# A change to a kernel

A Trainium2 kernel in Tile for eight cores. Each change is traced through the code before it is run; then its result is given, and at the end why.

## The inputs

From the reference program:

~~~python
kernel_name = 'mk_macaron_d1_jaxref_r8_591c04'
~~~

The reference program's inputs, by name, type and shape, before any split over the cores:

~~~text
L0_attn_x: bfloat16 [4, 512, 128]
L0_attn_Wa: bfloat16 [128, 16]
L0_attn_ba: bfloat16 [16]
L0_attn_We: bfloat16 [128, 16]
L0_attn_be: bfloat16 [16]
L0_attn_Wi: bfloat16 [128, 128]
L0_attn_Wo: bfloat16 [128, 128]
L0_attn_Wv: bfloat16 [128, 128]
L0_attn_Wout: bfloat16 [128, 128]
L0_attn_chi: bfloat16 [16]
L0_attn_beta_p: bfloat16 [16]
L0_attn_iv_p: bfloat16 [16]
L0_attn_ov_p: bfloat16 [16]
L0_ffn_gate_w: bfloat16 [128, 8]
L0_ffn_Wg: bfloat16 [8, 128, 256]
L0_ffn_Wu: bfloat16 [8, 128, 256]
L0_ffn_Wd: bfloat16 [8, 256, 128]
~~~

## The kernel

This version passes the check below.

~~~python
from contextlib import ExitStack
import ml_dtypes
import numpy as np
import concourse.bass as bass
import concourse.tile as tile
from concourse import mybir
from concourse.libnrt import (
    PhysicalAddress,
    get_dma_mask_from_physical,
    logical_to_physical_core_id,
    TRN2_NUM_CORES_PER_NODE as NODE,
)
BF = mybir.dt.bfloat16
F16 = mybir.dt.float16
F32 = mybir.dt.float32
ALU = mybir.AluOpType
AF = mybir.ActivationFunctionType
AX = mybir.AxisListType.X
N_ROUNDS = 5
STEP = [16.0 ** -(r + 1) for r in range(N_ROUNDS)]
SAFE = 64.0
def input_shard_spec():
    return {"L0_attn_x": (("core_a", "core_b"), None, None)}
def _consts():
    p = np.arange(128)
    j = p % 16
    c32 = np.zeros((128, 17), np.float32)
    c32[:, 0] = j * STEP[0]
    c32[p, 1 + p // 8] = 1.0
    c16 = np.zeros((128, 2, 128), np.float16)
    for i in p:
        c16[i, 0, i ^ 4] = -1.0 if i % 8 < 4 else 1.0
    c16[p, 1, p // 8] = 1.0
    cbf = np.zeros((128, 512 + 8 * N_ROUNDS), np.float32)
    for r in range(N_ROUNDS):
        for k in p[j > 0]:
            cbf[k, 512 + 8 * r + k // 16] = STEP[r]
        if r + 1 < N_ROUNDS:
            for k in p:
                for m in range(k - k % 16, k - k % 16 + 16):
                    first = -(m % 16) * STEP[1] if r == 0 else 15 * (m % 16) * STEP[r + 1]
                    cbf[k, 128 * r + m] = -STEP[r] if k % 16 else first
    return c32, c16, cbf.astype(ml_dtypes.bfloat16)
def kernel(tc, ins, outs):
    nc = tc.nc
    out = outs[0]
    V, S, T, G = nc.vector, nc.scalar, nc.tensor, nc.gpsimd
    ET = mybir.EngineType
    def route(arm, rank):
        node = arm.logical - arm.logical % 8
        pd = logical_to_physical_core_id((node + rank) % NODE, arm.node_id_4, trn_type="TRN2")
        pa = PhysicalAddress.from_phys(pd, node_id=arm.node_id_4)
        return pa, get_dma_mask_from_physical(arm.pa.phys, pd)
    def peer_send(cc, dst, src, sem):
        n = None
        for arm in tc.SwitchCoreId([ET.Pool], n=4 * NODE):
            pa, mask = route(arm, arm.logical % 8 ^ 1)
            k = bin(mask).count("1")
            assert n in (None, k)
            n = k
            cc.remote_dma(dst, src, remote_sem=sem, pid=pa.pnc, routing_id=pa.rid, dma_engine_mask=mask)
        cc.wait_inc(sem, n, acquire=[dst])
    c32_np, c16_np, cbf_np = _consts()
    c32_d = nc.inline_tensor(c32_np, name="c32")
    cbf_d = nc.inline_tensor(cbf_np, name="cbf")
    c16_d = nc.inline_tensor(c16_np, name="c16")
    with (
        tc.sbuf_pool(name="const", bufs=1) as cp,
        tc.sbuf_pool(name="work", bufs=1) as wp,
        tc.sbuf_pool(name="rot", bufs=3) as rp,
        tc.sbuf_pool(name="probs", bufs=8) as pp,
        tc.psum_pool(name="psB", bufs=1) as pB,
        tc.psum_pool(name="psM", bufs=2) as pM,
        ExitStack() as phase,
    ):
        wrm = cp.tile([128, 512], BF, name="wrm")
        V.memset(wrm[:], 0.0)
        xb = cp.tile([128, 4, 128], BF, name="xb")
        S.preload_act_table_set("natural_log_exp_and_others")
        onesb = cp.tile([128, 128], BF, name="onesb")
        G.memset(onesb[:], 1.0)
        idb = cp.tile([128, 128], BF, name="idb")
        G.affine_select(out=idb[:], in_=onesb[:], pattern=[[-1, 128]], compare_op=ALU.is_equal, fill=0.0,
                        base=0, channel_multiplier=1)
        id16 = cp.tile([128, 128], F16, name="id16")
        G.tensor_copy(id16[:], idb[:])
        id16 = id16[:]
        id32 = cp.tile([128, 128], F32, name="id32")
        G.tensor_copy(id32[:], idb[:])
        id32 = id32[:]
        for arm in tc.SwitchCoreId([ET.SP], n=4 * NODE):
            halves = ins["L0_attn_x"][0].rearrange("(h p c) d -> p h c d", h=2, c=2)
            if arm.logical % 2:
                halves = halves[:, ::-1]
            nc.sync.dma_start(out=xb[:].rearrange("p (h c) d -> p h c d", h=2), in_=halves)
        gwb = cp.tile([128, 8], BF, name="gwb")
        nc.sync.dma_start(out=gwb[:], in_=ins["L0_ffn_gate_w"][:, :])
        c32 = cp.tile([128, 17], F32, name="c32s")
        c16 = cp.tile([128, 2, 128], F16, name="c16s")
        cbf = cp.tile([128, 512 + 8 * N_ROUNDS], BF, name="cbfs")
        wg = cp.tile([128, 8, 256], BF, name="wg")
        wu = cp.tile([128, 8, 256], BF, name="wu")
        wd = cp.tile([128, 8, 2, 128], BF, name="wd")
        def load_experts(q):
            es = slice(4 * q, 4 * q + 4)
            nc.sync.dma_start(out=wg[:, es], in_=ins["L0_ffn_Wg"][es].rearrange("e d i -> d e i"))
            nc.sync.dma_start(out=wu[:, es], in_=ins["L0_ffn_Wu"][es].rearrange("e d i -> d e i"))
            nc.sync.dma_start(out=wd[:, es], in_=ins["L0_ffn_Wd"][es].rearrange("e (p h) d -> p e h d", h=2))
        load_experts(0)
        nc.scalar.dma_start(out=c32[:], in_=c32_d[:, :])
        nc.scalar.dma_start(out=c16[:], in_=c16_d[:, :, :])
        prm = cp.tile([128, 4], BF, name="prm")
        for i, nm in enumerate(["L0_attn_beta_p", "L0_attn_iv_p", "L0_attn_ov_p", "L0_attn_chi"]):
            src = ins[nm][:].unsqueeze(1).unsqueeze(2).to_broadcast([16, 8, 1])
            nc.sync.dma_start(out=prm[:, i : i + 1], in_=src)
        nc.sync.dma_start(out=cbf[:], in_=cbf_d[:, :])
        load_experts(1)
        wqk = cp.tile([128, 2, 128], BF, name="wqk")
        nc.sync.dma_start(out=wqk[:, 0], in_=ins["L0_attn_Wi"][:, :])
        nc.sync.dma_start(out=wqk[:, 1], in_=ins["L0_attn_Wo"][:, :])
        wv = cp.tile([128, 160], BF, name="wv")
        nc.sync.dma_start(out=wv[:, 0:128], in_=ins["L0_attn_Wv"][:, :])
        nc.sync.dma_start(out=wv[:, 128:144], in_=ins["L0_attn_We"][:, :])
        nc.sync.dma_start(out=wv[:, 144:160], in_=ins["L0_attn_Wa"][:, :])
        wo = cp.tile([128, 128], BF, name="wo")
        nc.sync.dma_start(out=wo[:], in_=ins["L0_attn_Wout"][:, :])
        bias = cp.tile([128, 32], BF, name="bias")
        nc.sync.dma_start(out=bias[:, 0:16], in_=ins["L0_attn_be"][:].unsqueeze(0).to_broadcast([128, 16]))
        nc.sync.dma_start(out=bias[:, 16:32], in_=ins["L0_attn_ba"][:].unsqueeze(0).to_broadcast([128, 16]))
        ones32 = cp.tile([16, 1], F32, name="ones32")
        G.memset(ones32[:], 1.0)
        cen = cp.tile([128, 2, 8], BF, name="cen")
        eps = cp.tile([128, 1], F32, name="eps")
        G.memset(eps[:], 1e-5)
        va = [wp.tile([128, 2, 16, 10], F16, name=f"va{i}") for i in range(2)]
        for i in range(2):
            G.memset(va[i][:, :, :, 9:10], 1.0)
        affo = wp.tile([128, 2, 8], F32, name="affo")
        xTo = wp.tile([128, 256], F16, name="xTo")
        gath = wp.tile([128, 8, 256], BF, name="gath")
        for q in range(4):
            V.memzero(gath[:, 2 * q : 2 * q + 2])
        with tc.collective(
            replica_groups=[list(range(8))],
            shared_outs=[affo[:], xTo[:], gath[:]],
            sems=5,
        ) as cc, tc.manual_schedule(engines={ET.PE, ET.Activation, ET.DVE, ET.Pool}):
            def warm(n, cols=256):
                if not n:
                    return
                wps = pB.tile([128, 512], F32, name="wps", tag="at")
                for _ in range(n):
                    T.matmul(wps[:, 0:cols], lhsT=wrm[:, 0:128], rhs=wrm[:, 0:cols], start=True, stop=True)
            def warm2(n, cols):
                wps = pM.tile([128, 512], F32, name="wps", tag="m")
                for _ in range(n):
                    T.matmul(wps[:, 0:cols], lhsT=wrm[:, 0:128], rhs=wrm[:, 0:cols], start=True, stop=True)
            warm(4, 512)
            def bf16_parts(x, nm):
                parts = [wp.tile([128, 2, 128], BF, name=f"part{i}" + nm) for i in range(2)]
                G.tensor_copy(parts[0][:], x[:])
                G.tensor_tensor(out=parts[1][:], in0=x[:], in1=parts[0][:], op=ALU.subtract)
                return parts
            def rstd(rs, mv):
                S.activation(out=rs, in_=mv, func=AF.Ln, bias=eps[:])
                S.activation(out=rs, in_=rs, func=AF.Exp, scale=-0.5)
            def ffn(pF, x, nt, nm, tail, pads, st=None, xt=None):
                full = nt == 4
                mv = wp.tile([128, nt, 2], F32, name="mv" + nm)
                rs = wp.tile([128, nt], F32, name="rs" + nm)
                n = nt // 2
                if full:
                    xt = wp.tile([128, nt, 128], BF, name="xt" + nm)
                    raws = [pool.tile([128, n, 128], BF, name="raw", tag=tag) for pool, tag in ((pM, "m"), (pB, "y"))]
                lg = pM.tile([128, 512], F32, name="m", tag="m")
                lgv = lg[:, 0 : 8 * nt].rearrange("p (t e) -> p t e", e=8)
                if full:
                    for g in range(2):
                        for t in range(n):
                            T.transpose(raws[g][:, t], x[:, n * g + t], idb[:])
                    st = wp.tile([128, nt, 6], F32, name="st" + nm)
                    for t in range(nt):
                        V.bn_stats(st[:, t], x[:, t])
                    for g in range(2):
                        S.copy(xt[:, n * g : n * g + n], raws[g][:])
                if full:
                    cps = pF.tile([128, 512], F32, name="cps", tag="gu0")
                    T.matmul(cps[:, 0:8], lhsT=onesb[:], rhs=gwb[:], start=True, stop=True)
                for t in range(n):
                    V.bn_aggr(mv[:, t], st[:, t])
                if full:
                    V.tensor_scalar(out=cen[:, 0], in0=cps[:, 0:8], scalar1=-1.0 / 128, scalar2=None, op0=ALU.mult)
                for t in range(n, nt):
                    V.bn_aggr(mv[:, t], st[:, t])
                if full:
                    V.scalar_tensor_tensor(out=cen[:, 1], in0=cps[:, 0:8], scalar=-1.0 / 128, in1=cen[:, 0],
                                           op0=ALU.mult, op1=ALU.subtract)
                warm(*pads[0])
                for t in range(nt):
                    for i, rhs in enumerate((gwb[:], cen[:, 0], cen[:, 1])):
                        T.matmul(lgv[:, t], lhsT=xt[:, t], rhs=rhs, start=(i == 0), stop=(i == 2))
                rstd(rs[:], mv[:, :, 1])
                warm(*pads[1])
                mx = wp.tile([128, nt], F32, name="mx" + nm)
                aff = wp.tile([128, nt, 8], F32, name="aff" + nm)
                rden = wp.tile([128, 4], F32, name="rden" + nm)
                z = wp.tile([128, nt, 8], F32, name="z" + nm)
                V.tensor_reduce(out=mx[:], in_=lgv, op=ALU.max, axis=AX)
                bc = lambda a: a.unsqueeze(2).to_broadcast([128, nt, 8])
                V.tensor_tensor(out=z[:], in0=lgv, in1=bc(mx[:]), op=ALU.subtract)
                if full:
                    V.tensor_tensor(out=z[:], in0=z[:], in1=bc(rs[:]), op=ALU.mult)
                    S.activation(out=aff[:], in_=z[:], func=AF.Exp)
                else:
                    for t in range(nt):
                        S.activation(out=aff[:, t], in_=z[:, t], func=AF.Exp, scale=rs[:, t : t + 1])
                    peer_send(cc, affo[:], aff[:], cc.sems[2])
                S.preload_act_table(AF.Silu)
                xn = wp.tile([128, 2, 128], F16, name="xn" + nm)
                xps = pM.tile([128, 2, 128], F16, name="m", tag="m")
                V.tensor_scalar(out=xn[:, 0], in0=x[:, 0], scalar1=mv[:, 0, 0:1], scalar2=rs[:, 0:1],
                                op0=ALU.subtract, op1=ALU.mult)
                T.transpose(xps[:, 0], xn[:, 0], id16)
                V.tensor_scalar(out=xn[:, 1], in0=x[:, 1], scalar1=mv[:, 1, 0:1], scalar2=rs[:, 1:2],
                                op0=ALU.subtract, op1=ALU.mult)
                T.transpose(xps[:, 1], xn[:, 1], id16)
                warm(*pads[2])
                x16 = wp.tile([128, 2, 128], F16, name="x16" + nm)
                rep = wp.tile([128, 4, 8, 16], F32, name="rep" + nm)
                def norm_rep(eng, src, q, n):
                    eng.tensor_tensor(out=rep[:, q : q + n], in0=src[:, :, 0:8].unsqueeze(3).to_broadcast([128, n, 8, 16]),
                                      in1=rden[:, q : q + n].unsqueeze(2).unsqueeze(3).to_broadcast([128, n, 8, 16]),
                                      op=ALU.mult)
                def norm(src, q, n):
                    if q:
                        V.tensor_copy(x16[:], xps[:])
                    V.tensor_reduce(out=rden[:, q : q + n], in_=src[:], op=ALU.add, axis=AX)
                    V.reciprocal(rden[:, q : q + n], rden[:, q : q + n])
                    if full:
                        V.tensor_copy(x16[:], xps[:])
                norm(aff, 0, nt)
                if full:
                    norm_rep(G, aff[:, 2:4], 2, 2)
                    norm_rep(V, aff[:, 0:2], 0, 2)
                else:
                    norm_rep(G, aff[:], 0, 2)
                    norm(affo, 2, 2)
                    norm_rep(V, affo[:], 2, 2)
                affn = wp.tile([128, 2, 8], F32, name="affn" + nm)
                affh = wp.tile([128, 2, 8], F32, name="affh" + nm)
                y = wp.tile([128, 2, 128, 4], F16, name="y" + nm)
                yw = [wp.tile([128, 2, 128, 2], F16, name=f"yw{q}" + nm) for q in range(2)]
                yw2 = wp.tile([128, 2, 2, 128], F16, name="yw2" + nm)
                yl = [wp.tile([128, 2, 128], F16, name=f"yl{q}" + nm) for q in range(2)]
                gus, yps, hs, sls = {}, {}, {}, {}
                def pe_gu(e, k):
                    if e > 7:
                        return
                    gus[e, k] = pF.tile([128, 2, 256], F32, name="gu", tag=f"gu{k}")
                    for hf in range(2):
                        T.matmul(gus[e, k][:, hf], lhsT=(wg, wu)[k][:, e, hf::2], rhs=x16[:].rearrange("p t n -> p (t n)"),
                                 start=True, stop=True)
                def silu(e):
                    if e > 7:
                        return
                    sls[e] = rp.tile([128, 2, 256], F16, name="sl")
                    S.activation(out=sls[e][:], in_=gus[e, 0][:], func=AF.Silu)
                def mul_h(e, q=slice(0, 2)):
                    if q.start == 0:
                        hs[e] = rp.tile([128, 2, 256], F16, name="h")
                    V.tensor_tensor(out=hs[e][:, q], in0=sls[e][:, q], in1=gus[e, 1][:, q], op=ALU.mult)
                def pe_y(e):
                    if e < 0:
                        return
                    if e % 2 == 0 or e == 7:
                        pool, tag = {0: (pB, "y"), 2: (pM, "m"), 4: (pB, "at"), 6: (pM, "m"), 7: (pF, "gu0")}[e]
                        yps[e] = pool.tile([128, 2, 2, 128], F32, name="yp", tag=tag)
                    yp = yps[e][:, 0] if e > 5 else yps[e - e % 2][:, e % 2]
                    for t in range(2):
                        for hf in range(2):
                            T.matmul(yp[:, t], lhsT=hs[e][:, hf, t * 128 : (t + 1) * 128], rhs=wd[:, e, hf],
                                     start=(hf == 0), stop=(hf == 1))
                def y_out(q, t):
                    S.copy(y[:, t, :, 2 * q : 2 * q + 2].rearrange("p d e -> p e d"), yps[2 * q][:, :, t])
                def y_weigh(eng, q, t):
                    eng.tensor_tensor(out=yw[q][:, t], in0=y[:, t, :, 2 * q : 2 * q + 2],
                                      in1=w16[:, t, 2 * q : 2 * q + 2].unsqueeze(1).to_broadcast([128, 128, 2]), op=ALU.mult)
                def y_scale(t, e):
                    S.activation(out=yw2[:, t, e - 4], in_=yps[4][:, e - 4, t], func=AF.Copy, scale=w[:, t, e : e + 1])
                def y_last(e):
                    V.tensor_tensor(out=yl[e - 6][:], in0=yps[e][:, 0],
                                    in1=w16[:, :, e : e + 1].to_broadcast([128, 2, 128]), op=ALU.mult)
                cnt = wp.tile([128, N_ROUNDS], F32, name="cnt" + nm)
                ind = wp.tile([128, N_ROUNDS], BF, name="ind" + nm)
                thr = wp.tile([128, N_ROUNDS], F32, name="thr" + nm)
                junk = [wp.tile([128, 512], BF, name=f"junk{i}" + nm) for i in range(2)]
                jt = pM.tile([128, 512], F32, name="m", tag="m")
                T.matmul(jt[:, 0:16], lhsT=wrm[:, 0:128], rhs=wrm[:, 0:16], start=True, stop=True)
                mthr, tb = jt[:, 0:1], jt[:, 8:16]
                def count(r):
                    if r == 0:
                        V.tensor_scalar(out=junk[0][:], in0=at[:], scalar1=c32[:, 0:1], scalar2=None, op0=ALU.is_ge, op1=ALU.add,
                                        accum_out=cnt[:, 0:1])
                    else:
                        S.activation(out=junk[1][:], in_=at[:], func=AF.Sign, bias=thr[:, r : r + 1], accum_out=cnt[:, r : r + 1])
                def update(r, mid=lambda: None):
                    V.tensor_scalar(out=ind[:, r : r + 1], in0=cnt[:, r : r + 1], scalar1=-257.0 if r else 127.5, scalar2=None,
                                    op0=ALU.is_ge)
                    if r + 1 < N_ROUNDS:
                        T.matmul(mthr, lhsT=cbf[:, 128 * r : 128 * r + 128], rhs=ind[:, r : r + 1], start=False, stop=True,
                                 skip_group_check=True)
                        mid()
                        V.tensor_copy(thr[:, r + 1 : r + 2], mthr)
                def sums(r):
                    T.matmul(tb, lhsT=ind[:, r : r + 1].to_broadcast([128, 128]), rhs=cbf[:, 512 + 8 * r : 520 + 8 * r],
                             start=False, stop=True, skip_group_check=True)
                w = wp.tile([128, 2, 8], F32, name="w" + nm)
                w16 = wp.tile([128, 2, 8], F16, name="w16" + nm)
                def weights():
                    V.tensor_tensor(out=w[:], in0=affn[:], in1=tb[:, 0:8].unsqueeze(1).to_broadcast([128, 2, 8]), op=ALU.is_ge)
                    G.tensor_tensor(out=w16[:], in0=w[:], in1=affh[:], op=ALU.mult)
                def step(k, mid=lambda: None):
                    e = k + 1
                    pe_gu(e + 2, 0)
                    pe_gu(e + 1, 1)
                    last = k == N_ROUNDS - 1
                    if last:
                        mul_h(e, slice(0, 1))
                        update(k)
                        sums(k)
                    pe_y(e - 1)
                    mid()
                    silu(e + 2)
                    mul_h(e, slice(1, 2) if last else slice(0, 1) if e == 1 else slice(0, 2))
                def aff_T(t):
                    T.transpose(at[:, t], rep[:, t].rearrange("p e j -> p (e j)"), id32)
                at = pB.tile([128, 4, 128], F32, name="at", tag="at")
                pe_gu(0, 0)
                for t in range(4):
                    aff_T(t)
                silu(0)
                pe_gu(1, 0)
                pe_gu(2, 0)
                pe_gu(0, 1)
                pe_gu(1, 1)
                count(0)
                V.tensor_tensor(out=affn[:], in0=aff[:, 0:2, 0:8], in1=rden[:, 0:2].unsqueeze(2).to_broadcast([128, 2, 8]),
                                op=ALU.mult)
                G.tensor_scalar(out=affh[:], in0=affn[:], scalar1=0.5, scalar2=0.0, op0=ALU.mult, op1=ALU.add)
                parts = [x] if full else bf16_parts(x, nm)
                silu(1)
                silu(2)
                tail(-1)
                acc = []
                def start_acc(t):
                    acc.append(pF.tile([128, 128], F32, name="acc", tag=f"gu{t}"))
                    for i, part in enumerate(parts):
                        T.matmul(acc[t][:], lhsT=idb[:], rhs=part[:, t], start=(i == 0), stop=False)
                for k in range(7):
                    if k < N_ROUNDS - 1:
                        update(k, lambda: mul_h(k, (slice(0, 1), slice(1, 2))[k]) if k < 2 else None)
                        count(k + 1)
                        if k == 0:
                            mul_h(0, slice(1, 2))
                    step(k, lambda: weights() if k == 5 else None)
                    if k < 2 and not full:
                        warm2(2 * k + 1, 256)
                    if k == N_ROUNDS - 2:
                        for r in range(k + 1):
                            sums(r)
                    if k == 2:
                        y_out(0, 0)
                    if k == 4:
                        y_out(0, 1)
                        y_out(1, 0)
                    if k == 5:
                        G.tensor_tensor(out=w[:], in0=w[:], in1=affh[:], op=ALU.mult)
                        y_weigh(G, 0, 0)
                        y_out(1, 1)
                        y_weigh(G, 0, 1)
                        start_acc(0)
                    if k == 6:
                        for t, e in ((0, 4), (1, 4), (0, 5), (1, 5)):
                            y_scale(t, e)
                    tail(k)
                tail(7)
                start_acc(1)
                y_last(6)
                pe_y(7)
                y_weigh(V, 1, 1)
                y_weigh(V, 1, 0)
                y_last(7)
                terms = ([(0, yw[0][:, 0, :, e]) for e in range(2)]
                         + [(0, yw2[:, 0, 0]), (1, yw2[:, 1, 0])]
                         + [(t, yl[0][:, t]) for t in range(2)]
                         + [(1, yw[1][:, 1, :, e]) for e in range(2)] + [(0, yw2[:, 0, 1])]
                         + [(1, yw[0][:, 1, :, e]) for e in range(2)]
                         + [(0, yw[1][:, 0, :, e]) for e in range(2)]
                         + [(1, yw2[:, 1, 1])]
                         + [(t, yl[1][:, t]) for t in range(2)])
                for i, (t, term) in enumerate(terms):
                    T.matmul(acc[t][:], lhsT=id16, rhs=term, start=False, stop=i >= len(terms) - 2)
                return acc
            sg = cp.tile([128, 4], F32, name="sgp")
            gain = cp.tile([128, 1], F32, name="gain")
            ang = cp.tile([128, 2], F32, name="ang")
            cs = cp.tile([128, 2], F32, name="cs")
            rot = cp.tile([128, 2, 128], F16, name="rotm")
            def side(k):
                if k == -1:
                    S.activation(out=sg[:, 0:3], in_=prm[:, 0:3], func=AF.Tanh, scale=0.5)
                    S.activation(out=sg[:, 3:4], in_=prm[:, 3:4], func=AF.Tanh)
                    G.tensor_scalar(out=ang[:, 0:1], in0=sg[:, 0:1], scalar1=-float(np.pi / 2), scalar2=0.0,
                                    op0=ALU.mult, op1=ALU.add)
                    G.tensor_scalar(out=ang[:, 1:2], in0=sg[:, 0:1], scalar1=float(np.pi / 2), scalar2=float(np.pi / 2),
                                    op0=ALU.mult, op1=ALU.add)
                if k == 0:
                    S.activation(out=cs[:], in_=ang[:], func=AF.Sin)
                    G.tensor_scalar(out=sg[:, 1:3], in0=sg[:, 1:3], scalar1=0.5, scalar2=0.5, op0=ALU.mult, op1=ALU.add)
                    G.tensor_mul(gain[:], sg[:, 1:2], sg[:, 2:3])
                    G.tensor_mul(gain[:], gain[:], sg[:, 3:4])
                if k == 1:
                    G.tensor_scalar(out=cs[:], in0=cs[:], scalar1=gain[:], scalar2=0.0, op0=ALU.mult, op1=ALU.add)
                if k in (2, 3):
                    q = k - 2
                    G.tensor_scalar(out=rot[:, q], in0=(c16[:, 0], id16)[q], scalar1=cs[:, 1 - q : 2 - q], scalar2=0.0,
                                    op0=ALU.mult, op1=ALU.add)
                if k == 7:
                    G.tensor_tensor(out=rot[:, 0], in0=rot[:, 0], in1=rot[:, 1], op=ALU.add)
                if k == 7:
                    S.preload_act_table_set("natural_log_exp_and_others")
            pF = phase.enter_context(tc.psum_pool(name="psF", bufs=2))
            acc = ffn(pF, xb, 4, "f1", side, ((3, 256), (6, 256), (0, 256)))
            x1 = wp.tile([128, 2, 128], F32, name="x1")
            st = wp.tile([128, 2, 6], F32, name="sta")
            mv = wp.tile([128, 2, 2], F32, name="mva")
            rs = wp.tile([128, 2], F32, name="rsa")
            xn = wp.tile([128, 2, 128], F16, name="xna")
            xTt = wp.tile([128, 2, 128], F16, name="xTt")
            xT = xTt[:].rearrange("p t n -> p (t n)")
            for t in range(2):
                V.bn_stats(st[:, t], acc[t][:])
            for t in range(2):
                V.bn_aggr(mv[:, t], st[:, t])
            for func, src in ((AF.Ln, mv[:, :, 1]), (AF.Exp, rs[:])):
                for t in range(2):
                    S.activation(out=rs[:, t : t + 1], in_=src[:, t : t + 1], func=func,
                                 **(dict(bias=eps[:]) if func == AF.Ln else dict(scale=-0.5)))
            warm(7, 512)
            xps = [pool.tile([128, 128], F16, name="xps", tag=tag) for pool, tag in ((pM, "m"), (pB, "y"))]
            for t in range(2):
                V.tensor_scalar(out=xn[:, t], in0=acc[t][:], scalar1=mv[:, t, 0:1], scalar2=rs[:, t : t + 1],
                                op0=ALU.subtract, op1=ALU.mult)
                T.transpose(xps[t][:], xn[:, t], id16)
                if t == 0:
                    S.copy(x1[:, 1], acc[1][:])
            S.copy(x1[:, 0], acc[0][:])
            S.copy(xTt[:, 0], xps[0][:])
            V.tensor_copy(xTt[:, 1], xps[1][:])
            phase.close()
            pA = phase.enter_context(tc.psum_pool(name="psA", bufs=2))
            peer_send(cc, xTo[:], xT, cc.sems[1])
            q16 = wp.tile([128, 256], F16, name="q16")
            qm = wp.tile([128, 16, 256], F16, name="qm")
            kT = wp.tile([128, 2, 256], F16, name="kT")
            heads = c16[:, 1, 0:16]
            apr = wp.tile([128, 2, 16], F32, name="apr")
            def project(pool, tag, which, src):
                n = src.shape[1]
                ps = pool.tile([128, n], F32, name="qk", tag=tag)
                T.matmul(ps[:], lhsT=wqk[:, which], rhs=src, start=True, stop=True)
                return ps
            def mask_pair(src, t):
                V.tensor_tensor(out=qm[:, 0:2, 128 * t : 128 * t + 128], in0=src[:].unsqueeze(1).to_broadcast([128, 2, 128]),
                                in1=heads[:, 0:2].unsqueeze(2).to_broadcast([128, 2, 128]), op=ALU.mult)
            def mask_heads(eng, h0, h1):
                for h in range(h0, h1):
                    eng.tensor_scalar(out=qm[:, h], in0=q16[:], scalar1=c32[:, 1 + h : 2 + h], scalar2=0.0,
                                      op0=ALU.mult, op1=ALU.add)
            pvs, ezs = {}, {}
            def values_mm(i, src):
                n = 160 if i == 0 else 144
                ps = (pB, pM)[i].tile([128, 512], F32, name="pv", tag=("at", "m")[i])
                pvs[i] = pv = ps[:, 0 : 2 * n].rearrange("p (t n) -> p t n", n=n)
                for t in range(2):
                    T.matmul(pv[:, t], lhsT=src[:, t * 128 : (t + 1) * 128], rhs=wv[:, 0:n], start=True, stop=True)
                ezs[i] = ez = wp.tile([128, 2, n - 128], F32, name=f"ez{i}")
                V.tensor_tensor(out=ez[:], in0=pv[:, :, 128:n],
                                in1=bias[:, 0 : n - 128].unsqueeze(1).to_broadcast([128, 2, n - 128]), op=ALU.add)
            def values_gate(i):
                S.activation(out=ezs[i][:], in_=ezs[i][:], func=AF.Exp, scale=-1.0)
            def values_out(i):
                ez, pv = ezs[i], pvs[i]
                V.tensor_scalar(out=ez[:], in0=ez[:], scalar1=1.0, scalar2=None, op0=ALU.add)
                ex = wp.tile([128, 2, 16], F32, name=f"ex{i}")
                V.reciprocal(ex[:], ez[:, :, 0:16])
                for t in range(2):
                    V.tensor_tensor(out=va[i][:, t, :, 0:8],
                                    in0=pv[:, t, 0:128].rearrange("p (h d) -> p h d", d=8),
                                    in1=ex[:, t].unsqueeze(2).to_broadcast([128, 16, 8]), op=ALU.mult)
                (V, G)[i].tensor_copy(va[i][:, :, :, 8], ex[:])
                if i == 0:
                    G.tensor_scalar(out=apr[:], in0=ez[:, :, 16:32], scalar1=1e-8, scalar2=0.0, op0=ALU.mult, op1=ALU.add)
            qps = []
            for t, banks in enumerate((((pB, "at"), (pM, "m")), ((pM, "m"), (pB, "y")))):
                qps.append(project(*banks[0], 0, xTt[:, t]))
                kp = project(*banks[1], 1, xTt[:, t])
                mask_pair(qps[t], t)
                S.copy(kT[:, 0, 128 * t : 128 * t + 128], kp[:])
            S.copy(q16[:], project(pA, "a", 0, xT)[:])
            mask_heads(V, 2, 4)
            mask_heads(G, 8, 16)
            av = pB.tile([128, 2, 16, 16], F32, name="av", tag="y")
            units = [(i, pr) for i in range(2) for pr in range(8)]
            sps = {}
            def scores(u):
                i, pr = units[u]
                if u == 0:
                    sps[u] = [pM.tile([128, 2, 2, 128], F32, name="a0", tag="m"), pA.tile([128, 2, 2, 128], F32, name="a", tag="a")]
                    for t in range(2):
                        for kt in range(2):
                            T.matmul(sps[u][t][:, kt], lhsT=kT[:, i, kt * 128 : (kt + 1) * 128],
                                     rhs=qm[:, 0:2, 128 * t : 128 * t + 128], start=True, stop=True)
                    return
                sps[u] = sp = pA.tile([128, 2, 2, 256], F32, name="a", tag="a")
                for kt in range(2):
                    T.matmul(sp[:, kt], lhsT=kT[:, i, kt * 128 : (kt + 1) * 128],
                             rhs=qm[:, 2 * pr : 2 * pr + 2].rearrange("p h n -> p (h n)"), start=True, stop=True)
            def attend(u):
                i, pr = units[u]
                pe = pp.tile([128, 2, 2, 256], BF, name="pe")
                for t, sp in enumerate(sps[u] if u == 0 else [sps[u]]):
                    S.activation(out=pe[:, :, :, 128 * t : 128 * t + 128] if u == 0 else pe[:], in_=sp[:], func=AF.Exp,
                                 scale=float(1.0 / np.sqrt(8.0)))
                return pe
            def weigh(u, pe):
                i, pr = units[u]
                for z in range(2):
                    hd = 2 * pr + z
                    for kt in range(2):
                        for qt in range(2):
                            T.matmul(av[:, qt, hd, 0:10], lhsT=pe[:, kt, z, qt * 128 : (qt + 1) * 128],
                                     rhs=va[i][:, kt, hd], start=(u == 0 and z == kt == qt == 0), stop=True,
                                     skip_group_check=True)
            sq = wp.tile([128, 3, 256], F16, name="sq")
            nmx = wp.tile([128, 3, 16], F32, name="nmx")
            nm = wp.tile([16, 2], F32, name="nm")
            bad = wp.tile([16, 2], F32, name="bad")
            badb = wp.tile([16, 1], BF, name="badb")
            badi = wp.tile([1, 1], mybir.dt.int32, name="badi")
            def squares(k, src):
                V.tensor_tensor(out=sq[:, k], in0=src, in1=src, op=ALU.mult)
            def norms():
                ps = pM.tile([128, 512], F32, name="m", tag="m")
                nv = ps[:, 0:96].rearrange("p (k t h) -> p k t h", k=3, t=2)
                for k in range(3):
                    for t in range(2):
                        T.matmul(nv[:, k, t], lhsT=sq[:, k, t * 128 : (t + 1) * 128], rhs=heads, start=True, stop=True)
                V.tensor_reduce(out=nmx[:], in_=nv.rearrange("p k t h -> p k h t"), op=ALU.max, axis=AX)
            def range_flag(k):
                if k == 0:
                    V.tensor_tensor(out=nmx[:, 1], in0=nmx[:, 1], in1=nmx[:, 2], op=ALU.max)
                ps = pM.tile([128, 512], F32, name="m", tag="m")
                T.transpose(ps[0:16, 0:128], nmx[:, k], id32)
                V.tensor_reduce(out=nm[:, k : k + 1], in_=ps[0:16, 0:128], op=ALU.max, axis=AX)
            def range_flag2():
                V.tensor_tensor(out=bad[:, 0:1], in0=nm[:, 0:1], in1=nm[:, 1:2], op=ALU.mult)
                V.tensor_scalar(out=bad[:, 1:2], in0=bad[:, 0:1], scalar1=8.0 * SAFE * SAFE, scalar2=None, op0=ALU.is_le)
                V.tensor_scalar(out=badb[:], in0=bad[:, 1:2], scalar1=-1.0, scalar2=1.0, op0=ALU.mult, op1=ALU.add)
            def range_flag3():
                ps = pM.tile([128, 512], F32, name="m", tag="m")
                T.matmul(ps[0:1, 0:1], lhsT=badb[:], rhs=onesb[0:16, 0:1], start=True, stop=True)
                V.tensor_scalar(out=badi[:], in0=ps[0:1, 0:1], scalar1=0.0, scalar2=None, op0=ALU.is_gt)
            def attend_with_max(av):
                sc = float(1.0 / np.sqrt(8.0))
                av5 = av[:].rearrange("p t (g r) c -> p t g r c", r=4)
                va5 = [v[:].rearrange("p t (g r) c -> p t g r c", r=4) for v in va]
                vg = wp.tile([128, 4, 4, 10], F16, name="vg")
                qg = wp.tile([128, 4, 256], F16, name="qg")
                qm4 = qm[:].rearrange("p (g r) n -> p g r n", r=4)
                with tc.For_i(0, 4, 1) as g:
                    one = bass.ds(g, 1)
                    for i in range(2):
                        for kt in range(2):
                            V.tensor_copy(vg[:, 2 * i + kt].unsqueeze(1), va5[i][:, kt, one])
                    V.tensor_copy(qg[:].unsqueeze(1), qm4[:, one])
                    sums = pM.tile([128, 2, 4, 16], F32, name="m3", tag="m")
                    for r in range(4):
                        for qt in range(2):
                            sp = pB.tile([128, 512], F32, name="s2", tag="at")
                            T.matmul(sp[:], lhsT=qg[:, r, qt * 128 : (qt + 1) * 128], rhs=kT[:].rearrange("p i n -> p (i n)"),
                                     start=True, stop=True)
                            mx = rp.tile([128, 1], F32, name="mx")
                            V.tensor_reduce(out=mx[:], in_=sp[:], op=ALU.max, axis=AX, negate=True)
                            V.tensor_scalar(out=mx[:], in0=mx[:], scalar1=sc, scalar2=None, op0=ALU.mult)
                            pq = rp.tile([128, 4, 128], F16, name="pq")
                            S.activation(out=pq[:].rearrange("p k n -> p (k n)"), in_=sp[:], func=AF.Exp, scale=sc, bias=mx[:])
                            tp = pM.tile([128, 4, 128], F16, name="m2", tag="m")
                            for k in range(4):
                                T.transpose(tp[:, k], pq[:, k], id16)
                            pk = rp.tile([128, 4, 128], F16, name="pk")
                            V.tensor_copy(pk[:], tp[:])
                            for k in range(4):
                                T.matmul(sums[:, qt, r, 0:10], lhsT=pk[:, k], rhs=vg[:, k, r],
                                         start=(r == qt == k == 0), stop=True, skip_group_check=True)
                    for qt in range(2):
                        V.tensor_copy(av5[:, qt, one, :, 0:10], sums[:, qt, :, 0:10].unsqueeze(1))
            def fold_wout():
                wop = pM.tile([128, 512], F32, name="m", tag="m")
                T.matmul(wop[:, 0:128], lhsT=rot[:, 0], rhs=wo[:], start=True, stop=True)
                V.tensor_copy(woutp[:], wop[:, 0:128])
            dn = wp.tile([128, 2, 16], F32, name="dn")
            o = wp.tile([128, 2, 16, 8], F16, name="o")
            def finish(av, h0, h1):
                d = dn[:, :, h0:h1]
                V.tensor_tensor(out=d, in0=apr[:, :, h0:h1], in1=av[:, :, h0:h1, 9], op=ALU.mult)
                V.tensor_tensor(out=d, in0=d, in1=av[:, :, h0:h1, 8], op=ALU.add)
                V.reciprocal(d, d)
                V.tensor_tensor(out=o[:, :, h0:h1], in0=av[:, :, h0:h1, 0:8],
                                in1=d.unsqueeze(3).to_broadcast([128, 2, h1 - h0, 8]), op=ALU.mult)
            woutp = cp.tile([128, 128], F16, name="woutp")
            scores(0)
            values_mm(0, xT)
            mask_heads(V, 4, 6)
            scores(1)
            pes = {}
            done = 0
            for u in range(16):
                pes[u] = attend(u)
                if u >= 12:
                    weigh(u - 1, pes[u - 1])
                    done = u
                if u < 14:
                    scores(u + 2)
                if u == 0:
                    mask_heads(V, 6, 8)
                    values_gate(0)
                while u >= 3 and done < u and done < 2 * u - 5:
                    weigh(done, pes[done])
                    done += 1
                if u == 1:
                    values_out(0)
                if u == 2:
                    kp = project(pM, "m", 1, xTo[:])
                    V.tensor_copy(kT[:, 1], kp[:])
                if u == 3:
                    x1_parts = bf16_parts(x1, "x1")
                    values_mm(1, xTo)
                    for k, src in enumerate((q16[:], kT[:, 0], kT[:, 1])):
                        squares(k, src)
                if u == 5:
                    values_gate(1)
                    values_out(1)
                if u == 6:
                    norms()
                if u in (7, 8):
                    range_flag(u - 7)
                if u == 9:
                    range_flag2()
                    fold_wout()
                if u == 10:
                    range_flag3()
                if u in (12, 14):
                    h0, h1 = ((0, 8), (8, 12))[u // 2 - 6]
                    avs = wp.tile([128, 2, 16, 10], F32, name=f"avs{u}")
                    V.tensor_copy(avs[:, :, h0:h1], av[:, :, h0:h1, 0:10])
                    finish(avs, h0, h1)
                if u == 14:
                    warm(2, 512)
                if u == 13:
                    flag = nc.values_load(badi[:], min_val=0, max_val=1)
            weigh(15, pes[15])
            ao = [pA.tile([128, 128], F32, name="ao", tag="a") for t in range(2)]
            for t in range(2):
                for i, part in enumerate(x1_parts):
                    T.matmul(ao[t][:], lhsT=idb[:], rhs=part[:, t], start=(i == 0), stop=False)
            warm(2, 512)
            finish(av, 12, 16)
            with tc.If(flag > 0, preferred_fallthrough_block=True):
                attend_with_max(av)
                finish(av, 0, 16)
            oT = wp.tile([128, 256], F16, name="oT")
            x2 = wp.tile([128, 2, 128], F32, name="x2")
            oTp = [pool.tile([128, 128], F16, name="oTp", tag=tag) for pool, tag in ((pM, "m"), (pB, "at"))]
            x2T = pB.tile([128, 2, 128], F32, name="x2T", tag="y")
            for t in range(2):
                T.transpose(oTp[t][:], o[:, t].rearrange("p h d -> p (h d)"), id16)
            for t in range(2):
                for i, part in enumerate(x1_parts):
                    T.matmul(x2T[:, t], lhsT=part[:, t], rhs=idb[:], start=(i == t == 0), stop=False, skip_group_check=True)
            for t in range(2):
                cols = slice(t * 128, (t + 1) * 128)
                (S.copy, V.tensor_copy)[t](oT[:, cols], oTp[t][:])
            T.matmul(ao[0][:], lhsT=oT[:, 0:128], rhs=woutp[:], start=False, stop=True)
            T.matmul(x2T[:], lhsT=woutp[:], rhs=oT[:], start=False, stop=True, skip_group_check=True)
            T.matmul(ao[1][:], lhsT=oT[:, 128:256], rhs=woutp[:], start=False, stop=True)
            warm(4, 256)
            st2 = wp.tile([128, 2, 6], F32, name="stf2")
            xt2 = wp.tile([128, 2, 128], F16, name="xtf2")
            S.copy(xt2[:], x2T[:])
            for t in range(2):
                V.bn_stats(st2[:, t], ao[t][:])
                S.copy(x2[:, t], ao[t][:])
            phase.close()
            pF = phase.enter_context(tc.psum_pool(name="psF2", bufs=2))
            acc = ffn(pF, x2, 2, "f2", lambda k: None, ((0, 256), (9, 256), (4, 256)), st2, xt2)
            xf = gath[:, 0]
            V.tensor_copy(xf[:, 0:128], acc[0][:])
            S.copy(xf[:, 128:256], acc[1][:])
            n_eng = 8
            for arm in tc.SwitchCoreId([ET.Pool], n=4 * NODE):
                me = arm.logical % 8
                if me == 0:
                    cc.wait_inc(cc.sems[3], 3 * n_eng, acquire=[gath[:, 1:4]])
                    cc.wait_inc(cc.sems[4], 4 * n_eng, acquire=[gath[:, 4:8]])
                else:
                    pa, mask = route(arm, 0)
                    eng = [i for i in range(16) if mask >> i & 1][:n_eng]
                    assert len(eng) == n_eng
                    cc.remote_dma(gath[:, me], xf, remote_sem=cc.sems[3 + me // 4], pid=pa.pnc, routing_id=pa.rid,
                                  dma_engine_mask=sum(1 << i for i in eng))
        for q, eng in ((0, nc.sync), (1, nc.scalar)):
            eng.dma_start(
                out=out[2 * q : 2 * q + 2].rearrange("b (h p c) d -> p (b h) (c d)", h=2, c=2),
                in_=gath[:, 4 * q : 4 * q + 4],
            )
~~~

## The check

Each version is built for the chip and then run in the instruction-level simulator with its race detector on. The run must end, and the outputs must be finite and agree with the reference within bounds. A version can fail by a data race, a semaphore race, a deadlock, NaN or inf, wrong values, a read of memory that it has not written, or a refusal by the build. The simulator fills memory that was never written with NaN and refuses most reads of bytes that still belong to an earlier tile. Tile gives a tile its slot at its first write; tiles of one tag take their slots in the order in which the code first writes them, while other ready work may be reordered; a deadlock over slots is found when the kernel is built.

## Change 1, to the kernel above

~~~diff
--- before.py
+++ after.py
@@ -363,8 +363,8 @@
                         if k == 0:
                             mul_h(0, slice(1, 2))
                     step(k, lambda: weights() if k == 5 else None)
-                    if k < 2 and not full:
-                        warm2(2 * k + 1, 256)
+                    if k == 1 and not full:
+                        warm2(2, 256)
                     if k == N_ROUNDS - 2:
                         for r in range(k + 1):
                             sums(r)
~~~

### Trace

1. There is one hunk, in `ffn`'s `for k in range(7)` loop. Before it, `if k < 2 and not full: warm2(2 * k + 1, 256)` ran 1 matmul at k=0 and 3 at k=1. After it, `if k == 1 and not full: warm2(2, 256)` runs 2 matmuls at k=1 only. It touches pool `pM`, tag `m` (2 slots), the PE queue, and the constant `wrm`. No semaphore, shape of a live tensor or DRAM address changes.

2. Which calls reach it? The first `ffn` has nt=4, so `full` is true and the branch is skipped before and after. Only the second call, `ffn(pF, x2, 2, "f2", ...)`, with `full` false, is affected. One `wps` tile of tag `m` disappears there, and the other goes from 3 writes to 2.

3. Are the operands written and legal? `T.matmul(wps[:, 0:cols], lhsT=wrm[:, 0:128], rhs=wrm[:, 0:cols], start=True, stop=True)` has cols=256. `wrm` is [128, 512] BF, filled by `V.memset(wrm[:], 0.0)` at the top. The output is 256 fp32, 1024 bytes of one 2 KiB bank. Nothing reads `wps`, so neither its values nor the number of matmuls reaches an output.

4. Slots of tag `m` in the second call, in first-write order: `lg`, `xps`, `jt`, `wps` (k=1), `yps[2]`, `yps[6]`. Previously two `wps` tiles stood between `jt` and `yps[2]`. Question: does having one fewer tile push some tile onto the slot that `jt` holds and close a cycle?

5. `jt` is written by its 16-column matmul, then used as `mthr` in `update(0..3)`, as `tb` in `sums`, and last in `weights()` at k=5. It therefore holds one bank, call it A, from before k=0 to k=5. Bank B is left for whatever comes between.

6. If slots alternated strictly, the earlier code would give jt=A, the first wps=B, the second wps=A at k=1. PE would then wait for `weights()` at k=5, which needs the `sums` matmuls behind the warm one on PE's own order: a cycle. That version passes, so a tile must take whichever slot is free. Under that allocation the new sequence is wps=B, `yps[2]`=B, and `yps[6]` takes whichever of A or B is free. Even strict alternation would give wps=B, yps[2]=A, so the point rests on the free-slot finding above, which the passing code forces.

7. First trip, k=0: no warm tile now. B still belongs to `xps`, whose reader is `V.tensor_copy(x16[:], xps[:])` inside `norm(affo, 2, 2)`. That copy must precede `pe_gu(0, 0)`, which reads `x16`, so it finishes before any step.
Middle trip, k=1: after `step(1)`, `wps` is written in B, which needs only that copy of `xps`. No new wait points forward.

8. k=2: `step(2)` has e=3, and `pe_y(2)` opens `yps[2]` from (pM, "m"). Its slot needs `wps` released, that is the 2 PE matmuls queued earlier on PE, which complete in program order. It then stays live through `y_out(1, 0)` at k=4 and `y_out(1, 1)` at k=5.
Last trip, k=6: `pe_y(6)` opens `yps[6]`. `jt` is past `weights()` at k=5, and `yps[2]` past its `y_out(1, 1)`; either bank serves, and neither wait depends on a later instruction.

9. Could `start=True` in the warm matmuls disturb a running accumulation? The Trainium skill's PSUM page says such a first matmul clears the written-bits of the whole bank on the quadrants it writes. `wps` is in B, while `mthr` and `tb`, which use `start=False` between k=0 and k=4, are in A. `acc` tiles live in `psF2`, and `at` in `pB`. The bits of `jt` are untouched.

10. Does anything rely on the removed matmuls for order? They increment nothing explicit, and Tile generates the waits from accesses. Neighbours on PE at k=0 are `pe_y(0)` and its companions before, and the `update(1)` matmul after, which reads `ind[:, 1:2]` and is ordered by that access. `sums` order and the `affo` arrival, `cc.wait_inc(sem, n, acquire=[dst])`, are unaffected.

11. Weighing: the riskiest new relation is `yps[2]` following a single `wps` in the slot beside `jt`. It closes by step 6 and by PE's program order. What remains is less idle-filling work on PE, a timing matter only. No fault was found; the forecast is that the version passes.

Verdict before the run: it passes the check (chance of passing: 96 in 100).

### Result

The version passed the check.

## Why change 1 passed

A near version deadlocked:

~~~text
concourse.bass_interp.DeadlockException: Deadlock detected!
Tile wps_2782 (needed by I-2783, InstMatmult from kernel.py::157) is waiting for a slot of tag 'm' of pool 'psM' (bufs=2); all of that tag's slots are held by m_2682, yp_2773.
If the tiles on a line above must be live at the same time, raise bufs= for their tag or give some of them another tag.
Core 0, ins I-2784, InstMatmult from kernel.py::157 deadlocked waiting for instruction I-2783, InstMatmult from kernel.py::157 to start in instruction I-2784
Core 0, ins I-2787, InstMatmult from kernel.py::310 deadlocked waiting for instruction I-2784, InstMatmult from kernel.py::157 to start in instruction I-2787
[cut]
~~~

From that version to this one:

~~~diff
--- before.py
+++ after.py
@@ -364,5 +364,5 @@
                             mul_h(0, slice(1, 2))
                     step(k, lambda: weights() if k == 5 else None)
-                    if k in (1, 2) and not full:
+                    if k == 1 and not full:
                         warm2(2, 256)
                     if k == N_ROUNDS - 2:
~~~

The `"m"` tag of `pM` has two slots in the second `ffn` call. `jt` keeps one from its opening matmul, before the loop, until `weights()` reads `tb` at k=5. Every other `m` tile before that must pass through the remaining slot. At k=1 that works: the single `warm2(2, 256)` tile follows `xps`, whose reader `V.tensor_copy(x16[:], xps[:])` precedes the expert matmuls, and nothing reads `wps`, so its slot is free once its own two matmuls end. `yps[2]` then takes it in `step(2)`.

The near version's condition `k in (1, 2)` adds another `warm2` call after `step(2)`. By then `yps[2]`, opened by `pe_y(2)` inside that step, holds the second slot until `y_out(1, 1)` at k=5. Its message names exactly these holders: "all of that tag's slots are held by m_2682, yp_2773" (`m_2682` is `jt`: `lg` and `xps`, also named `m`, have had their last reads by then). The warm matmul I-2783 waits, and the message lists a matmul from kernel.py::310 as stuck behind the warm matmuls; PE's order under `manual_schedule` thus blocks the later work that would free either slot. The line `if k == 1 and not full:` keeps every warm tile ahead of `yps[2]`. The rule on slots comes from the message and the code.

On a chip. No chip run of this version is shown, and a pass in the simulator leaves that open.

The trace in hindsight. The forecast was right. Steps 5, 7 and 8 decided it: `jt` holds one slot to k=5, and the warm tile at k=1 comes and goes in the other before `yps[2]` opens and stays to k=5. The near version's message confirms that holding pair.

Step 6 leaves a reason unsaid in "Even strict alternation would give wps=B, yps[2]=A, so the point rests on": with A held by `jt` until k=5, the same step's own argument makes that a cycle, and `yps[2]` must take B. The free-slot finding it falls back on is sound, since the passing kernel puts two `wps` tiles between `jt` and `yps[2]`. The result settles the doubt about the slots.

To carry over. When a filler tile is moved or repeated in a manually scheduled loop, list which tiles of its tag are live at each trip and check that a slot is free there without needing work queued behind it on the same engine.
